# A change to a kernel

A Trainium2 kernel in raw Bass. Each change is traced through the code before it is run; then its result is given, and at the end why.

## The inputs

From the reference program:

~~~python
kernel_name = 'mk_hybrid_d1_jaxref_r8_aa8dd6'
~~~

The reference program's inputs, by name, type and shape:

~~~text
L0_attn_a_x: float32 [4, 1024, 128]
L0_attn_a_gamma: float32 [128]
L0_attn_a_gWi: float32 [128, 128]
L0_attn_a_gWif: float32 [128, 128]
L0_attn_a_gWhf: float32 [128, 128]
L0_attn_a_gbhf: float32 [128]
L0_attn_a_lWi: float32 [2, 128, 128]
L0_attn_a_lWif: float32 [2, 128, 128]
L0_attn_a_lWhf: float32 [2, 128, 128]
L0_attn_a_lbhf: float32 [2, 128]
L0_attn_a_l_init_hidden: float32 [2, 128]
L0_attn_b_Wq: float32 [128, 128]
L0_attn_b_Wk: float32 [128, 128]
L0_attn_b_Wv: float32 [128, 128]
L0_attn_b_Wkl: float32 [128, 128]
L0_attn_b_Wvl: float32 [128, 128]
L0_attn_b_haar_Wk: float32 [4, 8, 8]
L0_attn_b_haar_Wv: float32 [4, 8, 8]
L0_attn_b_haar_scale: float32 [4]
L0_attn_b_Wg: float32 [128, 256]
L0_attn_b_bg: float32 [128]
L0_attn_b_Wgo: float32 [1, 128]
L0_attn_b_bgo: float32 [1]
L0_attn_b_Wo: float32 [128, 128]
L0_attn_b_bo: float32 [128]
L0_ffn_weight: float32 [128, 128]
~~~

## The kernel

This version passes the check below. Parts that the changes do not touch are left out, as marked.

~~~python
from contextlib import ExitStack
import concourse.bass as bass
from concourse import mybir
ALU = mybir.AluOpType
ACT = mybir.ActivationFunctionType
AX = mybir.AxisListType
F32 = mybir.dt.float32
BATCH, TOKENS, D = 4, 1024, 128
TC = 32
CHUNKS = TOKENS // TC
HEADS, DH = 16, 8
E9 = DH + 1
HG = 4
LEVELS = 5
LAG = 2
SCAN_TURNS = CHUNKS + LAG
FRONT = 3
PROJ = 4
ATTN = 5
TAIL = 6
TURNS = CHUNKS + TAIL
SV = BATCH * E9
VW = HEADS * SV
HALF = VW // 2
QW = HEADS * TC
OW = BATCH * HG * E9
NEG = -1.0e30
LN_EPS = 1.0e-5
ROUND = 1.5 * 2.0 ** 23
NORM_FLOOR = 1.0e-24 / D
MATS = ["i1", "f1", "r1", "i2", "f2", "r2", "gi", "gf", "gh", "wk", "wv", "qT", "klT", "vlT", "kT", "vT",
        "g1T", "g2T", "oT", "tern", "go"] + [f"hk{l}" for l in range(4)] + [f"hv{l}" for l in range(4)]
CONSTS = {"ident": 128, "means": LEVELS * 128, "causal": TC, "hmask": HEADS, "bmask": BATCH, "gmask": HG,
          "addmask": 3 * TC, "neghalf": 2, "ones": 128}
def build(nc, ins, out):
    with ExitStack() as ctx:
        def sb(name, shape):
            return ctx.enter_context(nc.sbuf_tensor(name, shape, F32))
        def ps(name, shape=(128, 512)):
            return ctx.enter_context(nc.psum_tensor(name, list(shape), F32))
        sems = {}
        def S(name):
            if name not in sems:
                sems[name] = ctx.enter_context(nc.semaphore(name))
            return sems[name]
        W = sb("W", [128, len(MATS) * 128])
        w = {n: W[:, 128 * k:128 * k + 128] for k, n in enumerate(MATS)}
        C = sb("C", [128, sum(CONSTS.values())])
        c_, at = {}, 0
        for n, k in CONSTS.items():
            c_[n] = C[:, at:at + k]
            at += k
        COLS = sb("COLS", [128, 12])
        ROWS = sb("ROWS", [2, 5 * 128 + 256])
        G1 = sb("G1", [128, 128])
        X = sb("X", [128, CHUNKS, 128])
        xn = sb("xn", [128, 128])
        XNT = sb("XNT", [128, CHUNKS, 128])
        GX = [sb(f"GX{p}", [128, 128]) for p in range(2)]
        HH = [sb(f"HH{p}", [128, TC + 1, 8, 2]) for p in range(2)]
        EF = [sb(f"EF{p}", [128, 8, 2]) for p in range(2)]
        TH = [sb(f"TH{p}", [128, 8, 2]) for p in range(2)]
        NH = [sb(f"NH{p}", [128, TC, 8]) for p in range(2)]
        TN = [sb(f"TN{p}", [128, TC, 8]) for p in range(2)]
        st = sb("st", [128, 6])
        sm = sb("sm", [128, 16])
        xl = sb("xl", [128, 128])
        wtmp = sb("wtmp", [128, 128])
        ws = sb("ws", [128, 18])
        hb = sb("hb", [128, 2])
        WL = sb("WL", [128, 6, BATCH * HG])
        WKL = W[:, 128 * MATS.index("hk0"):128 * MATS.index("hk0") + 512]
        WVL = W[:, 128 * MATS.index("hv0"):128 * MATS.index("hv0") + 512]
        lnb = {n: sb("ln_" + n, [128, 10]) for n in "abd"}
        VE = [sb(f"VE{p}", [128, LEVELS, HEADS, BATCH, E9]) for p in range(2)]
        VEL = [sb(f"VEL{p}", [128, HEADS, BATCH, E9]) for p in range(4)]
        KL = [sb(f"KL{p}", [128, 128]) for p in range(4)]
        KP = [sb(f"KP{p}", [128, 768]) for p in range(2)]
        KR = [sb(f"KR{p}", [128, 640]) for p in range(2)]
        QL = sb("QL", [128, BATCH, HEADS, TC])
        QG = [sb(f"QG{p}", [128, BATCH, HEADS, TC]) for p in range(2)]
        ST = sb("ST", [128, LEVELS, HEADS, BATCH, E9])
        DT = sb("DT", [128, LEVELS, HG * SV])
        qr = sb("qr", [128, 128])
        A = [sb(f"A{p}", [128, HEADS, TC]) for p in range(2)]
        SL, SR = sb("SL", [128, 3, HEADS, TC]), sb("SR", [128, 3, HEADS, TC])
        lmx, nmx = sb("lmx", [128, HEADS]), sb("nmx", [128, HEADS])
        RN, GO = sb("RN", [128, 96]), sb("GO", [128, 96, DH])
        GS, LT, GT, DF, h2s, xts, cd, la, laT, xb, gu, gu2, gt_, sg, ta, m2, mix, x3, ld, ldT = (
            sb(n, [128, 128]) for n in ("GS LT GT DF h2s xts cd la laT xb gu gu2 gt_ sg ta m2 mix x3 ld ldT").split())
        x4 = [sb(f"x4{p}", [128, 128]) for p in range(2)]
        ct = sb("ct", [128, 384])
        XM = sb("XM", [128, 640])
        EX = sb("EX", [128, 768])
        Z = [ps(f"Z{p}") for p in range(2)]
        PB = ps("PB")
        FR = ps("FR")
        RG = [ps(f"RG{p}") for p in range(2)]
        OB = ps("OB", (128, 2, 512))
        PN, PT, PE_ = PB[:, 0:256], PB[:, 256:384], PB[:, 384:512]
        ident, ones = c_["ident"], c_["ones"]
        zv = [Z[p][:, 0:256].rearrange("p (t l b) -> p t l b", l=2, b=4) for p in range(2)]
        pnv = PN.rearrange("p (t l b) -> p t l b", l=2, b=4)
        block = ctx.enter_context(nc.Block())
        def layers(i, j=None):
            return slice(0 if i < CHUNKS else 4, 8 if i >= LAG else 4)
        def turns(eng, body, last=None):
            for i in range(4):
                body(i, i % 2, i)
            with eng.Fori(4, CHUNKS - 3, 2) as i:
                for p in range(2):
                    body(i + p, p, 4)
            for i in range(CHUNKS - 2, TURNS):
                body(i, i % 2, i)
        def weights_vector(v):
            tern = w["tern"]
            v.wait_ge(S("mats"), 16)
            v.scalar_tensor_tensor(out=wtmp[:], in0=tern, scalar=-1.0, in1=tern, op0=ALU.mult, op1=ALU.max).then_inc(S("w1"), 1)
            v.wait_ge(S("w1"), 1)
            v.tensor_reduce(ws[:, 0:1], wtmp[:], AX.X, ALU.add).then_inc(S("w2"), 1)
            for n in ["hk0", "hk1", "hk2", "hk3", "hv0", "hv1", "hv2", "hv3"]:
                blk = w[n].rearrange("p (h e) -> p h e", e=DH)
                v.tensor_tensor(blk, blk, c_["hmask"].rearrange("p (h o) -> p h o", o=1).broadcast_to([128, HEADS, DH]),
                                ALU.mult).then_inc(S("w_blk"), 1)
            v.wait_ge(S("w_tot"), 1)
            v.tensor_scalar(ws[:, 1:2], PE_[:, 0:1], 1.0 / (D * D), LN_EPS, ALU.mult, ALU.max).then_inc(S("w3"), 1)
            v.wait_ge(S("w3"), 1)
            v.reciprocal(ws[:, 2:3], ws[:, 1:2]).then_inc(S("w4"), 1)
            v.wait_ge(S("w4"), 1)
            v.tensor_scalar(wtmp[:], tern, ws[:, 2:3], None, ALU.mult).then_inc(S("w5"), 1)
            v.wait_ge(S("w5"), 1)
            v.tensor_scalar(wtmp[:], wtmp[:], ROUND, None, ALU.add).then_inc(S("w5"), 1)
            v.wait_ge(S("w5"), 2)
            v.tensor_scalar(wtmp[:], wtmp[:], ROUND, None, ALU.subtract).then_inc(S("w5"), 1)
            v.wait_ge(S("w5"), 3)
            v.tensor_scalar(wtmp[:], wtmp[:], 1.0, -1.0, ALU.min, ALU.max).then_inc(S("w5"), 1)
            v.wait_ge(S("w5"), 4)
            v.tensor_scalar(tern, wtmp[:], ws[:, 1:2], None, ALU.mult).then_inc(S("w_tern"), 1)
            hs = COLS[:, 4:8]
            v.tensor_reduce(ws[:, 3:4], hs, AX.X, ALU.max).then_inc(S("w6"), 1)
            v.wait_ge(S("w6"), 1)
            v.tensor_scalar(ws[:, 4:8], hs, ws[:, 3:4], None, ALU.subtract).then_inc(S("w6"), 1)
            v.wait_ge(S("w_exp"), 1)
            v.tensor_reduce(ws[:, 12:13], ws[:, 8:12], AX.X, ALU.add).then_inc(S("w6"), 1)
            v.wait_ge(S("w6"), 3)
            v.reciprocal(ws[:, 13:14], ws[:, 12:13]).then_inc(S("w6"), 1)
            v.wait_ge(S("w6"), 4)
            v.tensor_scalar(ws[:, 14:18], ws[:, 8:12], ws[:, 13:14], None, ALU.mult).then_inc(S("w6"), 1)
            v.memset(WL[:], 1.0).then_inc(S("w6"), 1)
            v.wait_ge(S("w6"), 6)
            for l in range(1, LEVELS):
                v.tensor_scalar(WL[:, l, :], WL[:, l, :], ws[:, 13 + l:14 + l], None, ALU.mult).then_inc(S("w7"), 1)
            v.tensor_scalar(hb[:], COLS[:, 2:4], 0.5, None, ALU.mult).then_inc(S("w7"), 1)
            v.memset(ST[:], 0.0).then_inc(S("st0"), 1)
            for p in range(2):
                v.memset(VE[p][:], 1.0).then_inc(S("w7"), 1)
            for p in range(4):
                v.memset(VEL[p][:], 1.0).then_inc(S("w7"), 1)
            v.wait_ge(S("w7"), 11)
            for t_ in [VE[p][:, l] for p in range(2) for l in range(LEVELS)] + [VEL[p][:] for p in range(4)]:
                v.tensor_tensor(t_, t_, c_["bmask"].rearrange("p (o b q) -> p o b q", o=1, q=1).broadcast_to(
                    [128, HEADS, BATCH, E9]), ALU.mult).then_inc(S("w8"), 1)
        def weights_tensor(pe):
            pe.wait_ge(S("w2"), 1)
            nc.tensor.matmul(PE_[:, 0:1], ones, ws[:, 0:1], start=True, stop=True).then_inc(S("w_tot"), 1)
            pe.wait_ge(S("w_blk"), 8)
            for n in range(4):
                nc.tensor.matmul(FR[:, 128 * n:128 * n + 128], w["wk"], w[f"hk{n}"], start=True, stop=True)
            for n in range(4):
                mm = nc.tensor.matmul(RG[0][:, 128 * n:128 * n + 128], w["wv"], w[f"hv{n}"], start=True, stop=True)
            mm.then_inc(S("w_lev"), 1)
        def weights_scalar(act):
            act.wait_ge(S("w6"), 2)
            nc.scalar.activation(ws[:, 8:12], ws[:, 4:8], ACT.Exp).then_inc(S("w_exp"), 1)
            act.wait_ge(S("w_lev"), 1)
            nc.scalar.copy(WKL, FR[:]).then_inc(S("w_kvl"), 1)
            nc.scalar.copy(WVL, RG[0][:]).then_inc(S("w_kvl"), 1)
        def wk_of(l):
            return w["kT"] if l == 0 else WKL[:, 128 * l - 128:128 * l]
        def wv_of(l):
            return w["vT"] if l == 0 else WVL[:, 128 * l - 128:128 * l]
        def ln_stats(v, c, tag, src, ready):
            v.wait_ge(S("v_init"), 2)
            v.wait_ge(S(ready), c + 1)
            v.bn_stats(lnb[tag][:, 0:6], src).then_inc(S(tag + "_st"), 1)
        def ln_aggregate(v, c, tag):
            v.wait_ge(S(tag + "_st"), c + 1)
            v.sem_inc(S("alone"), 1)
            v.bn_aggr(lnb[tag][:, 6:8], lnb[tag][:, 0:6]).then_inc(S(tag + "_ag"), 1)
        def ln_epsilon(v, c, tag):
            v.wait_ge(S(tag + "_ag"), c + 1)
            v.tensor_scalar(lnb[tag][:, 8:9], lnb[tag][:, 7:8], LN_EPS, None, ALU.add).then_inc(S(tag + "_ve"), 1)
        def ln_root(g, c, tag):
            g.wait_ge(S(tag + "_ve"), c + 1)
            g.tensor_tensor(lnb[tag][:, 9:10], lnb[tag][:, 8:9], c_["neghalf"][:, 0:1], ALU.pow)\
                .then_inc(S(tag + "_rs"), 1)
        def ln_apply(v, c, tag, src, dst, used):
            v.wait_ge(S(tag + "_rs"), c + 1)
            v.wait_ge(S(used), c)
            v.tensor_scalar(dst, src, lnb[tag][:, 6:7], lnb[tag][:, 9:10], ALU.subtract, ALU.mult)\
                .then_inc(S(tag + "_ln"), 1)
        def layers(i):
            return slice(0 if i < CHUNKS else 4, 8 if i >= LAG else 4)
        def scan_tensor(pe, i, p, ii, t):
            if ii or t:
                pe.wait_ge(S("h"), i * TC + t)
            else:
                pe.wait_ge(S("v_init"), 5)
            prev = HH[p][:, t, :, 1] if t else HH[1 - p][:, TC, :, 1]
            for lay in range(2):
                if layers(ii).start <= 4 * lay < layers(ii).stop:
                    for m in range(0, 128, 32):
                        mm = nc.tensor.matmul(Z[p][m:m + 32, 8 * t + 4 * lay:8 * t + 4 * lay + 4],
                                              w[f"r{lay + 1}"][:, m:m + 32], prev[:, 4 * lay:4 * lay + 4],
                                              start=False, stop=False, skip_group_check=True)
            mm.then_inc(S("z"), 1)
        def scan_scalar(act, i, p, ii, t):
            cols = layers(ii)
            act.wait_ge(S("z"), i * TC + t + 1)
            nc.scalar.activation(TH[t % 2][:, cols, 1], Z[p][:, 8 * t + cols.start:8 * t + cols.stop],
                                 ACT.Tanh, scale=0.5).then_inc(S("th"), 1)
        def halves(v, n, hprev, nh, cols):
            v.scalar_tensor_tensor(out=EF[n % 2][:, cols, 0], in0=hprev[:, cols], scalar=-0.5, in1=nh[:, cols],
                                   op0=ALU.mult, op1=ALU.add)
            v.scalar_tensor_tensor(out=EF[n % 2][:, cols, 1], in0=hprev[:, cols], scalar=0.5, in1=nh[:, cols],
                                   op0=ALU.mult, op1=ALU.add).then_inc(S("ef"), 1)
        def scan_vector(v, i, p, ii, t):
            cols = layers(ii)
            flat = lambda a: a.rearrange("p a b -> p (a b)")
            v.wait_ge(S("th"), i * TC + t + 1)
            v.wait_ge(S("ef"), i * TC + t + 1)
            if t == 0 and ii >= LAG + 2:
                v.wait_ge(S("h2"), i - LAG - 1)
            v.tensor_tensor_scan(out=flat(HH[p][:, t + 1, cols, :]), data0=flat(TH[t % 2][:, cols, :]),
                                 data1=flat(EF[t % 2][:, cols, :]), initial=0.0, op0=ALU.mult,
                                 op1=ALU.add).then_inc(S("h"), 1)
            v.wait_ge(S("h"), i * TC + t + 1)
            if t < TC - 1:
                halves(v, t + 1, HH[p][:, t + 1, :, 1], NH[p][:, t + 1, :], cols)
            elif ii < SCAN_TURNS - 1:
                v.wait_ge(S("nh"), i + 2)
                halves(v, 0, HH[p][:, TC, :, 1], NH[1 - p][:, 0, :], layers(ii + 1))
        def norm_stats(v, c):
            v.bn_stats(st[:], X[:, c, :]).then_inc(S("n_st"), 1)
        def norm_aggregate(v, c):
            v.wait_ge(S("n_st"), c + 1)
            v.sem_inc(S("alone"), 1)
            v.bn_aggr(sm[:, 0:2], st[:]).then_inc(S("n_ag"), 1)
        def norm_epsilon(v, c):
            v.wait_ge(S("n_ag"), c + 1)
            v.tensor_scalar(sm[:, 2:3], sm[:, 1:2], LN_EPS, None, ALU.add).then_inc(S("n_ve"), 1)
        def norm_root(g, c):
            g.wait_ge(S("n_ve"), c + 1)
            g.tensor_tensor(sm[:, 3:4], sm[:, 2:3], c_["neghalf"][:, 0:1], ALU.pow).then_inc(S("n_rs"), 1)
        def norm_apply(v, c):
            v.wait_ge(S("n_rs"), c + 1)
            v.tensor_scalar(xl[:], X[:, c, :], sm[:, 0:1], sm[:, 3:4], ALU.subtract, ALU.mult).then_inc(S("n_xl"), 1)
            v.scalar_tensor_tensor(out=sm[:, 4:5], in0=sm[:, 1:2], scalar=sm[:, 3:4], in1=sm[:, 3:4],
                                   op0=ALU.mult, op1=ALU.mult).then_inc(S("n_v2"), 1)
        def norm_floor(v, c):
            v.wait_ge(S("n_v2"), c + 1)
            v.tensor_scalar(sm[:, 5:6], sm[:, 4:5], NORM_FLOOR, None, ALU.max).then_inc(S("n_mx"), 1)
        def norm_root_2(g, c):
            g.wait_ge(S("n_mx"), c + 1)
            g.tensor_tensor(sm[:, 6:7], sm[:, 5:6], c_["neghalf"][:, 0:1], ALU.pow).then_inc(S("n_rn"), 1)
        def norm_rms(v, c):
            v.wait_ge(S("n_rn"), c + 1)
            v.wait_ge(S("n_xl"), c + 1)
            v.wait_ge(S("n_t"), c)
            v.scalar_tensor_tensor(out=xn[:], in0=xl[:], scalar=sm[:, 6:7], in1=G1[:],
                                   op0=ALU.mult, op1=ALU.mult).then_inc(S("n_xn"), 1)
            v.tensor_tensor(X[:, c, :], X[:, c, :], xl[:], ALU.add).then_inc(S("n_r1"), 1)
        def norm_residual(v, c):
            v.wait_ge(S("n_xn"), c + 1)
            v.wait_ge(S("n_r1"), c + 1)
            v.tensor_tensor(X[:, c, :], X[:, c, :], xn[:], ALU.add).then_inc(S("n_r2"), 1)
        def norm_tensor(pe, c, cc):
            pe.wait_ge(S("n_xn"), c + 1)
            if cc >= TAIL + 1:
                pe.wait_ge(S("x4"), c - TAIL)
            nc.tensor.transpose(PT, xn[:], ident).then_inc(S("n_t"), 1)
        def norm_scalar(act, c):
            act.wait_ge(S("n_t"), c + 1)
            nc.scalar.copy(XNT[:, c, :], PT).then_inc(S("n_xt"), 1)
        def bias_tensor(pe, q):
            for k in range(2):
                nc.tensor.matmul(Z[q][:, 128 * k:128 * k + 128], ROWS[0:2, 0:128], ROWS[0:2, 640 + 128 * k:768 + 128 * k],
                                 start=(k == 0), stop=False, skip_group_check=True)
        def scan_input(pe, j, jj, q, lay, cand):
            if lay == 0:
                if jj >= CHUNKS:
                    return
                pe.wait_ge(S("n_xt"), j + 1)
                rhs = XNT[:, j, :].rearrange("p (b t) -> p t b", b=BATCH)
            else:
                if jj < LAG:
                    return
                rhs = HH[q][:, 1:TC + 1, 0:4, 1]
            only = 1 if jj >= CHUNKS else 0
            if cand:
                mm = nc.tensor.matmul(pnv[:, :, lay, :], w[f"i{lay + 1}"], rhs, start=(lay == only), stop=False,
                                      skip_group_check=True)
                if lay == (1 if jj >= LAG else 0):
                    mm.then_inc(S("pre_mm"), 1)
            else:
                nc.tensor.matmul(zv[q][:, :, lay, :], w[f"f{lay + 1}"], rhs, start=False, stop=False,
                                 skip_group_check=True)
        def cand_scalar(act, j, jj, q, step):
            lo = layers(jj)
# ... lines 310 to 319 left out
        def copy_states(g, i, c, p):
            g.wait_ge(S("h"), i * TC)
            g.wait_ge(S("cell_mm"), c)
            g.sem_inc(S("alone_g"), 1)
            g.tensor_copy(h2s[:].rearrange("p (b t) -> p b t", b=BATCH),
                          HH[p][:, 1:TC + 1, 4:8, 1].rearrange("p t b -> p b t")).then_inc(S("h2"), 1)
            g.tensor_copy(xts[:], XNT[:, c, :]).then_inc(S("f_in"), 1)
        def cell_tensor(pe, c):
            pe.wait_ge(S("h2"), c + 1)
            pe.wait_ge(S("f_in"), c + 1)
            pe.wait_ge(S("kr_out"), c - 1 if not isinstance(c, int) or c >= 1 else 0)
            nc.tensor.transpose(FR[:, 256:384], xts[:], ident)
            nc.tensor.matmul(FR[:, 0:128], h2s[:], w["gi"], start=True, stop=True)
            nc.tensor.matmul(FR[:, 128:256], ones[0:1, :], ROWS[0:1, 128:256], start=True, stop=False)
            nc.tensor.matmul(FR[:, 128:256], h2s[:], w["gf"], start=False, stop=False)
            nc.tensor.matmul(FR[:, 128:256], xts[:], w["gh"], start=False, stop=True).then_inc(S("cell_mm"), 1)
        def cell_scalar(act, c):
            act.wait_ge(S("cell_mm"), c + 1)
            act.wait_ge(S("x1"), c)
            nc.scalar.activation(ct[:, 0:128], FR[:, 0:128], ACT.Tanh).then_inc(S("ct1"), 1)
            nc.scalar.activation(ct[:, 256:384], FR[:, 128:256], ACT.Tanh, scale=0.5).then_inc(S("ct2"), 1)
        def cell_scalar_2(act, c):
            act.wait_ge(S("ct1"), c + 1)
            nc.scalar.activation(ct[:, 128:256], ct[:, 0:128], ACT.Tanh).then_inc(S("ct3"), 1)
        def cell_difference(v, c):
            v.wait_ge(S("ct2"), c + 1)
            v.wait_ge(S("ct3"), c + 1)
            v.tensor_tensor(cd[:], ct[:, 128:256], FR[:, 256:384], ALU.subtract).then_inc(S("cd1"), 1)
        def cell_gated(v, c):
            v.wait_ge(S("cd1"), c + 1)
            v.scalar_tensor_tensor(out=cd[:], in0=ct[:, 256:384], scalar=1.0, in1=cd[:], op0=ALU.add,
                                   op1=ALU.mult).then_inc(S("cd2"), 1)
        def cell_residual(v, c):
            v.wait_ge(S("cd2"), c + 1)
            v.scalar_tensor_tensor(out=X[:, c, :], in0=cd[:], scalar=0.5, in1=X[:, c, :], op0=ALU.mult,
                                   op1=ALU.add).then_inc(S("x1"), 1)
        def ffn1_transpose(pe, c):
            pe.wait_ge(S("a_ln"), c + 1)
            pe.wait_ge(S("cd1"), c + 1)
            if not isinstance(c, int) or c >= 1:
                pe.wait_ge(S("phi_a"), c)
            nc.tensor.transpose(FR[:, 256:384], la[:], ident).then_inc(S("t1"), 1)
        def ffn1_scalar(act, c):
            act.wait_ge(S("t1"), c + 1)
            nc.scalar.copy(laT[:], FR[:, 256:384]).then_inc(S("t1_out"), 1)
        def ffn1_tensor(pe, c):
            pe.wait_ge(S("t1_out"), c + 1)
            if not isinstance(c, int) or c >= 1:
                pe.wait_ge(S("gx"), c)
            nc.tensor.matmul(FR[:, 384:512], laT[:], w["tern"], start=True, stop=True).then_inc(S("y1"), 1)
        def ffn1_residual(v, c):
            v.wait_ge(S("y1"), c + 1)
            v.tensor_tensor(X[:, c, :], X[:, c, :], FR[:, 384:512], ALU.add).then_inc(S("x2"), 1)
# ... lines 373 to 383 left out
        def means_scalar(act, c, part):
            if part == 0:
                act.wait_ge(S("xm"), c + 1)
                act.wait_ge(S("pd"), c)
                nc.scalar.copy(XM[:, 0:512], FR[:]).then_inc(S("xm1"), 1)
            else:
                act.wait_ge(S("xm_b"), c + 1)
                nc.scalar.copy(XM[:, 512:640], FR[:, 0:128]).then_inc(S("xm2"), 1)
        def xm_(l):
            return XM[:, 128 * l:128 * l + 128]
# ... lines 394 to 402 left out
        def values_scalar(act, c, k, bs):
            act.wait_ge(S("pc"), c + 1)
            for b in bs:
                a = nc.scalar.activation(VE[k % 2][:, 0:4, :, b, 0:DH].rearrange("p l h e -> p (l h) e"),
                                         FR[:].rearrange("p (m e) -> p m e", e=DH), ACT.Copy,
                                         scale=c_["bmask"][:, b:b + 1])
            if b == BATCH - 1:
                a.then_inc(S("ve3"), 1)
        def queries_tensor(pe, c):
            pe.wait_ge(S("ve3"), c + 1)
            for n, (wt, l) in enumerate([(w["qT"], 0)] + [(wk_of(l), l) for l in range(3)]):
                m = nc.tensor.matmul(FR[:, 128 * n:128 * n + 128], wt, xm_(l), start=True, stop=True)
            m.then_inc(S("pa"), 1)
        def queries_copy(act, c):
            act.wait_ge(S("pa"), c + 1)
            nc.scalar.copy(qr[:], FR[:, 0:128]).then_inc(S("qr"), 1)
# ... lines 419 to 428 left out
        def minimum(v, c, first):
            v.wait_ge(S("qr" if first else "pb"), c + 1)
            if first:
                v.tensor_scalar(EX[:, 0:512], FR[:], 0.0, None, ALU.min).then_inc(S("mna"), 1)
            else:
                v.tensor_scalar(EX[:, 512:768], FR[:, 0:256], 0.0, None, ALU.min).then_inc(S("mnb"), 1)
        def exponential(act, c, first):
            act.wait_ge(S("mna" if first else "mnb"), c + 1)
            part = EX[:, 0:512] if first else EX[:, 512:768]
            nc.scalar.activation(part, part, ACT.Exp).then_inc(S("ea" if first else "eb"), 1)
# ... lines 439 to 458 left out
        def gate_x_tensor(pe, c):
            pe.wait_ge(S("phi_a"), c + 1)
            nc.tensor.matmul(FR[:, 0:128], w["g1T"], xm_(0), start=True, stop=True).then_inc(S("gx_mm"), 1)
        def gate_x_scalar(act, c, cc, k):
            act.wait_ge(S("gx_mm"), c + 1)
            if cc < CHUNKS - 1:
                act.wait_ge(S("t1"), c + 2)
            nc.scalar.copy(GX[k % 2][:], FR[:, 0:128]).then_inc(S("gx"), 1)
        def keys_tensor(pe, c, cc):
            pe.wait_ge(S("gx"), c + 1)
            if cc < CHUNKS - 1:
                pe.wait_ge(S("x2"), c + 2)
            for n, (wt, l) in enumerate([(wk_of(3), 3), (wk_of(4), 4), (w["klT"], 0)]):
                nc.tensor.matmul(FR[:, 128 * n:128 * n + 128], wt, xm_(l), start=True, stop=True)
            nc.tensor.matmul(FR[:, 384:512], xm_(0), w["vlT"], start=True, stop=True).then_inc(S("pb"), 1)
        def expand_values(act, src, dst):
            for b in range(BATCH):
                a = nc.scalar.activation(dst[:, :, b, 0:DH], src.rearrange("p (h e) -> p h e", e=DH), ACT.Copy,
                                         scale=c_["bmask"][:, b:b + 1])
            return a
        def local_scalar(act, c, k):
            act.wait_ge(S("mnb"), c + 1)
            nc.scalar.copy(KL[k][:], FR[:, 256:384]).then_inc(S("kl"), 1)
            expand_values(act, FR[:, 384:512], VEL[k]).then_inc(S("vl"), 1)
# ... lines 483 to 509 left out
        def blocks_of(cc):
            return min(cc, 2) + 1
        def use_of(c, cc, what, n):
            R = blocks_of(cc)
            base = 10 * c - 3 if cc >= 2 else 8 * cc
            first = 1 if cc >= 2 else 0
            off = n if what == "l" else R + (n if n < 2 else n + 1) if what == "s" else R + (2 if n == 0 else 6)
            return base + off, (first + off) % 2
        def take(pe, c, cc, what, n):
            use, bank = use_of(c, cc, what, n)
            if not isinstance(use, int) or use >= 2:
                pe.wait_ge(S("ring_read"), use - 1)
            return RG[bank]
# ... lines 523 to 555 left out
        def ring_ready(v, c, cc, what, n):
            use, bank = use_of(c, cc, what, n)
            v.wait_ge(S("ring_mm"), use + 1)
            return RG[bank]
        def increase_vector(v, c, cc, n):
# ... lines 561 to 563 left out
            L = 3 - n
# ... lines 565 to 578 left out
        def out_of(n):
            return OB[:, n // 3, OW * (n % 3):OW * (n % 3) + OW].rearrange("p (b g e) -> p b g e", b=BATCH, e=E9)
        def past_tensor(pe, c, cc, k, l):
# ... lines 582 to 586 left out
            for b in range(BATCH):
                for i in range(HG):
                    m = nc.tensor.matmul(out_of(l)[TC * i:TC * i + TC, b, :, :], KP[k % 2][:, TC * b:TC * b + TC],
                                         ST[:, l, HG * i:HG * i + HG, b, :], start=l % 3 == 0 and b == 0, stop=False,
                                         skip_group_check=True)
            m.then_inc(S("past"), 1)
        def mask_vector(v, c, cc, l):
            bank = ring_ready(v, c, cc, "s", l)
            if cc >= 1 or l >= 2:
                v.wait_ge(S("av"), 5 * c + l - 1)
            v.tensor_tensor(A[l % 2][:], bank[:].rearrange("p (h t) -> p h t", t=TC),
                            c_["causal"].rearrange("p (o t) -> p o t", o=1).broadcast_to([128, HEADS, TC]),
                            ALU.mult).then_inc(S("ring_read"), 1)
        def own_tensor(pe, c, cc, k, l):
            pe.wait_ge(S("ring_read"), use_of(c, cc, "s", l)[0] + 1)
            pe.wait_ge(S("ve3") if l < 4 else S("ve4"), c + 1)
            for g in range(HG):
                for i in range(HG):
                    m = nc.tensor.matmul(out_of(l)[TC * i:TC * i + TC, :, g, :], A[l % 2][:, HG * i + g, :],
                                         VE[k % 2][:, l, HG * i + g, :, :],
                                         start=l % 3 == 0 and cc == 0 and g == 0, stop=True, skip_group_check=True)
            m.then_inc(S("av"), 1)
        def local_mask(v, c, cc, r):
            bank = ring_ready(v, c, cc, "l", r)
            if r == 0:
                v.wait_ge(S("avl"), c)
            v.tensor_tensor(SL[:, r], bank[:].rearrange("p (h t) -> p h t", t=TC),
                            c_["addmask"][:, TC * r:TC * r + TC].rearrange("p (o t) -> p o t", o=1)
                            .broadcast_to([128, HEADS, TC]), ALU.add).then_inc(S("ring_read"), 1)
        def local_turn(v, c, cc, r):
            flat = lambda a: a.rearrange("p h t -> p (h t)")
            if r == 1:
                v.transpose(flat(SR[:, 1]), ring_ready(v, c, cc, "l", 1)[:]).then_inc(S("ring_read"), 1)
            else:
                v.wait_ge(S("ring_read"), use_of(c, cc, "l", r)[0] + 1)
                v.transpose(flat(SR[:, r]), flat(SL[:, r])).then_inc(S("lt"), 1)
        def local_max(v, c, cc, half):
            R, hs = blocks_of(cc), slice(8 * half, 8 * half + 8)
            if half == 0:
                v.wait_ge(S("lt"), (2 * c - 2 if cc >= 2 else cc) + (2 if cc >= 2 else 1))
                if cc >= 1:
                    v.wait_ge(S("ring_read"), use_of(c, cc, "l", 1)[0] + 1)
            v.tensor_reduce(lmx[:, hs], SR[:, 0:R, hs].rearrange("p r h t -> p h r t"), AX.XY, ALU.max)\
                .then_inc(S("lm"), 1)
        def local_shift(v, c):
            v.wait_ge(S("lm"), 2 * c + 2)
            v.tensor_scalar(nmx[:], lmx[:], -(DH ** -0.5), None, ALU.mult).then_inc(S("nm"), 1)
        def local_exp(act, c, cc, hs):
            if hs[0] == 0:
                act.wait_ge(S("nm"), c + 1)
            for h in hs:
                part = SR[:, 0:blocks_of(cc), h, :]
                a = nc.scalar.activation(part, part, ACT.Exp, scale=DH ** -0.5, bias=nmx[:, h:h + 1])
            if hs[-1] == HEADS - 1:
                a.then_inc(S("lx"), 1)
        def local_back(v, c, cc, r):
            if r == 0:
                v.wait_ge(S("lx"), c + 1)
            m = v.transpose(SL[:, r].rearrange("p h t -> p (h t)"), SR[:, r].rearrange("p h t -> p (h t)"))
            if r == blocks_of(cc) - 1:
                m.then_inc(S("pl"), 1)
        def local_tensor(pe, c, cc, k, r):
            if r == 0:
                pe.wait_ge(S("pl"), c + 1)
                pe.wait_ge(S("vl"), c + 1)
            for g in range(HG):
                for i in range(HG):
                    m = nc.tensor.matmul(out_of(LEVELS)[TC * i:TC * i + TC, :, g, :], SL[:, r, HG * i + g, :],
                                         VEL[(k - r) % 4][:, HG * i + g, :, :], start=False, stop=True,
                                         skip_group_check=True)
            if r == blocks_of(cc) - 1:
                m.then_inc(S("avl"), 1)
# ... lines 659 to 661 left out
            if step == 0:
                v.wait_ge(S("av"), 5 * c + 5)
                v.wait_ge(S("avl"), c + 1)
                v.tensor_scalar(RN[:].rearrange("p (n m) -> p n m", n=2), ob[:, :, :, DH], 1.0e-6, None,
                                ALU.max).then_inc(S("r1"), 1)
            if step == 1:
                v.wait_ge(S("r1"), c + 1)
                v.reciprocal(RN[:], RN[:]).then_inc(S("r2"), 1)
            if step == 2:
                v.wait_ge(S("r2"), c + 1)
                v.tensor_tensor(RN[:], RN[:], WL[:].rearrange("p l m -> p (l m)"), ALU.mult).then_inc(S("r3"), 1)
            if step == 3:
                v.wait_ge(S("r3"), c + 1)
                v.tensor_tensor(GO[:].rearrange("p (n m) e -> p n m e", n=2), ob[:, :, :, 0:DH],
                                RN[:].rearrange("p (n m o) -> p n m o", n=2, o=1)
                                .broadcast_to([128, 2, 3 * BATCH * HG, DH]), ALU.mult).then_inc(S("go"), 1)
        def levels_sum(v, c):
            v.wait_ge(S("go"), c + 1)
            v.tensor_reduce(GS[:], go[:, 0:LEVELS, :].rearrange("p l q -> p q l"), AX.X, ALU.add).then_inc(S("gs"), 1)
        def outputs_turn(v, c):
            v.transpose(LT[:], go[:, LEVELS, :]).then_inc(S("ltr"), 1)
            v.wait_ge(S("gs"), c + 1)
            v.transpose(GT[:], GS[:]).then_inc(S("gtr"), 1)
        def difference(v, c):
            v.wait_ge(S("gtr"), c + 1)
            v.wait_ge(S("ltr"), c + 1)
            v.tensor_tensor(DF[:], LT[:], GT[:], ALU.subtract).then_inc(S("df"), 1)
        def gate_tensor(pe, c, cc):
            pe.wait_ge(S("df"), c + 1)
            pe.wait_ge(S("tn1"), c + TAIL + 1 if cc + TAIL < SCAN_TURNS else SCAN_TURNS)
            nc.tensor.matmul(PE_, w["g2T"], DF[:], start=True, stop=True).then_inc(S("gh"), 1)
        def gate_sum(v, c, p):
            v.wait_ge(S("gh"), c + 1)
            v.tensor_tensor(gu[:], PE_, GX[p][:], ALU.add).then_inc(S("gu"), 1)
        def gate_tanh(act, c):
            act.wait_ge(S("gu"), c + 1)
            nc.scalar.activation(gt_[:], gu[:], ACT.Tanh, scale=0.5, bias=hb[:, 0:1]).then_inc(S("gth"), 1)
        def gate_biased(v, c):
            v.wait_ge(S("gu"), c + 1)
            v.tensor_scalar(gu2[:], gu[:], COLS[:, 2:3], None, ALU.add).then_inc(S("gu2"), 1)
        def gate_silu(v, c):
            v.wait_ge(S("gu2"), c + 1)
            v.wait_ge(S("gth"), c + 1)
            v.scalar_tensor_tensor(out=sg[:], in0=gt_[:], scalar=1.0, in1=gu2[:], op0=ALU.add,
                                   op1=ALU.mult).then_inc(S("sg"), 1)
        def alpha_tensor(pe, c):
            pe.wait_ge(S("sg"), c + 1)
            nc.tensor.matmul(PE_, w["go"], sg[:], start=True, stop=True).then_inc(S("al"), 1)
        def alpha_scalar(act, c):
            act.wait_ge(S("al"), c + 1)
            nc.scalar.activation(ta[:], PE_, ACT.Tanh, scale=0.25, bias=hb[:, 1:2]).then_inc(S("ta"), 1)
        def mix_gated(v, c):
            v.wait_ge(S("ta"), c + 1)
            v.scalar_tensor_tensor(out=m2[:], in0=ta[:], scalar=1.0, in1=DF[:], op0=ALU.add, op1=ALU.mult)\
                .then_inc(S("m2"), 1)
        def mix_sum(v, c):
            v.wait_ge(S("m2"), c + 1)
            v.scalar_tensor_tensor(out=mix[:], in0=m2[:], scalar=0.5, in1=GT[:], op0=ALU.mult, op1=ALU.add)\
                .then_inc(S("mix"), 1)
        def output_tensor(pe, c):
            pe.wait_ge(S("mix"), c + 1)
            nc.tensor.matmul(PE_, ones[0:1, :], ROWS[0:1, 256:384], start=True, stop=False)
            nc.tensor.matmul(PE_, mix[:], w["oT"], start=False, stop=True).then_inc(S("po"), 1)
        def output_residual(v, c):
            v.wait_ge(S("po"), c + 1)
            v.tensor_tensor(x3[:], PE_, X[:, c, :], ALU.add).then_inc(S("x3"), 1)
        def ffn2_transpose(pe, c):
            pe.wait_ge(S("d_ln"), c + 1)
            nc.tensor.transpose(PE_, ld[:], ident).then_inc(S("t2"), 1)
        def ffn2_scalar(act, c):
            act.wait_ge(S("t2"), c + 1)
            nc.scalar.copy(ldT[:], PE_).then_inc(S("t2_out"), 1)
        def ffn2_tensor(pe, c):
            pe.wait_ge(S("t2_out"), c + 1)
            nc.tensor.matmul(PE_, ldT[:], w["tern"], start=True, stop=True).then_inc(S("y2"), 1)
        def ffn2_residual(v, c, k):
            v.wait_ge(S("y2"), c + 1)
            v.wait_ge(S(f"out{k % 2}"), 32 * (c - k % 2) + 16)
            v.tensor_tensor(x4[k % 2][:], PE_, x3[:], ALU.add).then_inc(S("x4"), 1)
        def store(sp, c, k):
            sp.wait_ge(S("x4"), c + 1)
            for b in range(BATCH):
                sp.dma_start(out[b].rearrange("(c t) d -> t c d", t=TC)[:, c, :], x4[k % 2][TC * b:TC * b + TC, :])\
                    .then_inc(S(f"out{k % 2}"), 16)
        FIRST, LAST = 7, CHUNKS - 1
        def turns(eng, body):
            for i in range(FIRST):
                body(i, i % 4, i)
            with eng.Fori(FIRST, LAST - 3, 4) as i:
                for n in range(4):
                    body(i + n, (FIRST + n) % 4, FIRST)
            for i in range(LAST, TURNS):
                body(i, i % 4, i)
        def alive(ii, lag):
            return 0 <= ii - lag < CHUNKS
        @block.tensor
        def _(pe):
            pe.wait_ge(S("consts"), 48)
            for p in range(2):
                pe.wait_ge(S(f"out{p}"), 16)
            pe.wait_ge(S("mats"), 16)
            norm_tensor(pe, 0, 0)
            bias_tensor(pe, 0)
            scan_input(pe, 0, 0, 0, 0, False)
            scan_input(pe, 0, 0, 0, 0, True)
            weights_tensor(pe)
            def turn(i, m, ii):
                p, kp, ka = m % 2, (m - PROJ) % 4, (m - ATTN) % 4
                front, proj, attn, tail = (alive(ii, x) for x in (FRONT, PROJ, ATTN, TAIL))
                f, q, c, e = i - FRONT, i - PROJ, i - ATTN, i - TAIL
                qq, cc, ee = ii - PROJ, ii - ATTN, ii - TAIL
                for t in range(TC):
                    if ii < SCAN_TURNS:
                        scan_tensor(pe, i, p, ii, t)
                    if ii + 1 < CHUNKS and t == 22:
                        norm_tensor(pe, i + 1, ii + 1)
                    if ii + 1 < SCAN_TURNS:
                        if t == 22:
                            bias_tensor(pe, 1 - p)
                        if t == 23:
                            scan_input(pe, i + 1, ii + 1, 1 - p, 1, False)
                        if t == 24:
                            scan_input(pe, i + 1, ii + 1, 1 - p, 0, False)
                        if t == 25:
                            scan_input(pe, i + 1, ii + 1, 1 - p, 0, True)
                            scan_input(pe, i + 1, ii + 1, 1 - p, 1, True)
                    if tail:
                        if t == 3:
                            gate_tensor(pe, e, ee)
                        if t == 7:
                            alpha_tensor(pe, e)
                        if t == 11:
                            output_tensor(pe, e)
                        if t == 18:
                            ffn2_transpose(pe, e)
                        if t == 20:
                            ffn2_tensor(pe, e)
                    if proj and t == 12:
                        gate_x_tensor(pe, q)
                    if front:
                        if t == 0:
                            cell_tensor(pe, f)
                        if t == 12:
                            ffn1_transpose(pe, f)
                        if t == 14:
                            ffn1_tensor(pe, f)
                        if t == 23:
                            means_tensor(pe, f, 0)
                        if t == 25:
                            means_tensor(pe, f, 1)
                    if proj:
                        if t == 4:
                            values_tensor(pe, q, qq)
                        if t == 7:
                            queries_tensor(pe, q)
                        if t == 16:
                            keys_tensor(pe, q, qq)
                        if t == 20:
                            rows_tensor(pe, q, qq, kp, 0)
                        if t == 28:
                            rows_tensor(pe, q, qq, kp, 1)
                    if attn:
                        R = blocks_of(cc)
                        if t in (1, 2, 5) and (1, 2, 5).index(t) < R:
                            local_scores(pe, c, cc, ka, (1, 2, 5).index(t))
                        if t in (3, 8, 12, 15, 19):
                            past_tensor(pe, c, cc, ka, (3, 8, 12, 15, 19).index(t))
                        if t in (6, 9, 14, 18, 22):
                            level_scores(pe, c, cc, ka, (6, 9, 14, 18, 22).index(t))
                        if t in (10, 13, 17, 21, 25):
                            own_tensor(pe, c, cc, ka, (10, 13, 17, 21, 25).index(t))
                        if t in (11, 24):
                            increase_tensor(pe, c, cc, ka, (11, 24).index(t))
                        if t in (26, 27, 28) and t - 26 < R:
                            local_tensor(pe, c, cc, ka, t - 26)
            turns(pe, turn)
        @block.scalar
        def _(act):
            act.wait_ge(S("v_init"), 2)
            norm_scalar(act, 0)
            for n in range(3):
                cand_scalar(act, 0, 0, 0, n)
            weights_scalar(act)
            def turn(i, m, ii):
                p, kp = m % 2, (m - PROJ) % 4
                front, proj, attn, tail = (alive(ii, x) for x in (FRONT, PROJ, ATTN, TAIL))
                f, q, c, e = i - FRONT, i - PROJ, i - ATTN, i - TAIL
                cc = ii - ATTN
                for t in range(TC):
                    if ii < SCAN_TURNS:
                        scan_scalar(act, i, p, ii, t)
                    if ii + 1 < CHUNKS and t == 23:
                        norm_scalar(act, i + 1)
                    if ii + 1 < SCAN_TURNS and t in (27, 28, 29):
                        cand_scalar(act, i + 1, ii + 1, 1 - p, t - 27)
                    if tail:
                        if t == 5:
                            gate_tanh(act, e)
                        if t == 8:
                            alpha_scalar(act, e)
                        if t == 19:
                            ffn2_scalar(act, e)
                    if proj and t == 13:
                        gate_x_scalar(act, q, ii - PROJ, kp)
                    if front:
                        if t == 1:
                            cell_scalar(act, f)
                        if t == 2:
                            cell_scalar_2(act, f)
                        if t == 13:
                            ffn1_scalar(act, f)
                        if t == 24:
                            means_scalar(act, f, 0)
                        if t == 26:
                            means_scalar(act, f, 1)
                    if proj:
                        if t in (5, 6):
                            values_scalar(act, q, kp, (2 * t - 10, 2 * t - 9))
                        if t == 8:
                            queries_copy(act, q)
                        if t in (8, 9, 10, 11):
                            queries_expand(act, q, ii - PROJ, range(4 * t - 32, 4 * t - 28))
                        if t == 9:
                            exponential(act, q, True)
                        if t == 17:
                            local_scalar(act, q, kp)
                        if t == 18:
                            exponential(act, q, False)
                        if t in (21, 22):
                            rows_scalar(act, q, kp, t - 21)
                        if t == 29:
                            rows_scalar(act, q, kp, 2)
                    if attn and t in (15, 16, 17, 18):
                        local_exp(act, c, cc, range(4 * t - 60, 4 * t - 56))
            turns(act, turn)
        @block.vector
        def _(v):
            for p in range(2):
                v.memset(TH[p][:], 0.0).then_inc(S("v_init"), 1)
            v.wait_ge(S("consts"), 48)
            for p in range(2):
                v.wait_ge(S(f"out{p}"), 16)
            for l in range(2):
                v.tensor_scalar(HH[1][:, TC, 4 * l:4 * l + 4, 1], ones[:, 0:4], COLS[:, l:l + 1], None,
                                ALU.mult).then_inc(S("v_init"), 1)
            v.tensor_scalar(G1[:], G1[:], 1.0, None, ALU.add).then_inc(S("v_init"), 1)
            v.wait_ge(S("x_in"), 64)
            norm_stats(v, 0)
            norm_aggregate(v, 0)
            norm_epsilon(v, 0)
            norm_apply(v, 0)
            norm_floor(v, 0)
            v.wait_ge(S("v_init"), 5)
            norm_rms(v, 0)
            norm_residual(v, 0)
            v.wait_ge(S("nh"), 1)
            halves(v, 0, HH[1][:, TC, :, 1], NH[0][:, 0, :], slice(0, 4))
            weights_vector(v)
            def turn(i, m, ii):
                p, kp, ke = m % 2, (m - PROJ) % 4, (m - TAIL) % 4
                front, proj, attn, tail = (alive(ii, x) for x in (FRONT, PROJ, ATTN, TAIL))
                f, q, c, e = i - FRONT, i - PROJ, i - ATTN, i - TAIL
                cc = ii - ATTN
                for t in range(TC):
                    if ii < SCAN_TURNS:
                        scan_vector(v, i, p, ii, t)
                    if ii + 1 < CHUNKS:
                        if t == 1:
                            norm_stats(v, i + 1)
                        if t == 2:
                            norm_aggregate(v, i + 1)
                        if t == 3:
                            norm_epsilon(v, i + 1)
                        if t == 5:
                            norm_apply(v, i + 1)
                        if t == 7:
                            norm_floor(v, i + 1)
                        if t == 11:
                            norm_rms(v, i + 1)
                        if t == 13:
                            norm_residual(v, i + 1)
                    if tail:
                        if t == 0:
                            levels_sum(v, e)
                        if t == 1:
                            outputs_turn(v, e)
                        if t == 2:
                            difference(v, e)
                        if t == 4:
                            gate_sum(v, e, ke % 2)
                        if t == 5:
                            gate_biased(v, e)
                        if t == 6:
                            gate_silu(v, e)
                        if t == 9:
                            mix_gated(v, e)
                        if t == 10:
                            mix_sum(v, e)
                        if t == 12:
                            output_residual(v, e)
                        if t == 13:
                            ln_stats(v, e, "d", x3[:], "x3")
                        if t == 14:
                            ln_aggregate(v, e, "d")
                        if t == 15:
                            ln_epsilon(v, e, "d")
                        if t == 17:
                            ln_apply(v, e, "d", x3[:], ld[:], "t2")
                        if t == 21:
                            ffn2_residual(v, e, ke)
                    if front:
                        if t == 3:
                            cell_difference(v, f)
                        if t == 4:
                            cell_gated(v, f)
                        if t == 5:
                            cell_residual(v, f)
                        if t == 6:
                            ln_stats(v, f, "a", X[:, f, :], "x1")
                        if t == 7:
                            ln_aggregate(v, f, "a")
                        if t == 8:
                            ln_epsilon(v, f, "a")
                        if t == 11:
# ... lines 986 to 996 left out
                    if proj:
# ... lines 998 to 1001 left out
                        if t == 17:
                            minimum(v, q, False)
                        if t == 19:
                            features(v, q, kp, False)
                    if attn:
                        R = blocks_of(cc)
# ... lines 1008 to 1031 left out
        def _(g):
            g.wait_ge(S("consts"), 48)
            norm_root(g, 0)
            norm_root_2(g, 0)
            def turn(i, m, ii):
                p, kp = m % 2, (m - PROJ) % 4
                front, proj, attn, tail = (alive(ii, x) for x in (FRONT, PROJ, ATTN, TAIL))
                f, q, c, e = i - FRONT, i - PROJ, i - ATTN, i - TAIL
                cc = ii - ATTN
                if attn and cc >= 1 or tail:
                    g.wait_ge(S("st"), 8 * c)
                if front:
                    copy_states(g, i, f, 1 - p)
                if ii + 1 < CHUNKS:
                    norm_root(g, i + 1)
                    norm_root_2(g, i + 1)
                if front:
                    ln_root(g, f, "a")
                if proj:
                    queries_pool(g, q, kp, (0, 1, 2, 3))
                if tail:
                    ln_root(g, e, "d")
                if front:
                    ln_root(g, f, "b")
                if attn:
                    if front:
                        g.wait_ge(S("b_rs"), f + 1)
                    else:
                        g.wait_ge(S("d_rs"), e + 1)
                    for n in range(2):
                        state_pool(g, c, cc, n)
            turns(g, turn)
        @block.sync
        def _(sp):
            sp.dma_start(C[:], ins["consts"]).then_inc(S("consts"), 16)
            for b in range(BATCH):
                sp.dma_start(X[TC * b:TC * b + TC, :, :],
                             ins["x"][b].rearrange("(c t) d -> t c d", t=TC)).then_inc(S("x_in"), 16)
            sp.dma_start(G1[:], ins["gamma_rows"]).then_inc(S("consts"), 16)
            sp.dma_start(COLS[:], ins["cols"]).then_inc(S("consts"), 16)
            sp.dma_start(ROWS[0:1, :], ins["rows"][0:1, :]).then_inc(S("out0"), 16)
            sp.dma_start(ROWS[1:2, :], ins["rows"][1:2, :]).then_inc(S("out1"), 16)
            sp.dma_start(W[:], ins["mats"]).then_inc(S("mats"), 16)
            def turn(i, m, ii):
                if alive(ii, TAIL):
                    store(sp, i - TAIL, (m - TAIL) % 4)
            turns(sp, turn)
            for p in range(2):
                sp.wait_ge(S(f"out{p}"), 32 * CHUNKS + 16)
def kernel(**inputs):
# ... lines 1082 to 1085 left out
    A, B_ = "L0_attn_a_", "L0_attn_b_"
# ... lines 1087 to 1099 left out
    cols = np.concatenate([a[A + "l_init_hidden"].T, a[B_ + "bg"].reshape(D, 1),
                           np.broadcast_to(a[B_ + "bgo"].reshape(1, 1), (D, 1)),
                           np.broadcast_to(a[B_ + "haar_scale"].reshape(1, 4), (D, 4)),
                           np.zeros((D, 4), np.float32)], axis=1)
    rows = np.zeros((2, 5 * 128 + 256), np.float32)
    rows[0:2, 0:128] = a[A + "lbhf"]
    rows[0, 128:256] = a[A + "gbhf"]
    rows[0, 256:384] = a[B_ + "bo"]
    rows[:, 640:896] = np.tile(np.repeat(np.eye(2, dtype=np.float32), BATCH, axis=1), (1, TC))
    s, t = np.arange(TC)[:, None], np.arange(TC)[None, :]
    means = np.zeros((128, LEVELS, 128), np.float32)
    for l in range(LEVELS):
        size = 2 ** l
# ... lines 1113 to 1115 left out
    causal = np.tile((s <= t).astype(np.float32), (BATCH, 1))
    add = np.concatenate([np.where(s <= t, 0.0, NEG), np.zeros((TC, TC)), np.where(s > t, 0.0, NEG)], axis=1)
    consts = np.concatenate([np.eye(128), means.reshape(128, -1), causal,
                             np.repeat(np.eye(HEADS), DH, axis=0), np.repeat(np.eye(BATCH), TC, axis=0),
                             np.tile(np.repeat(np.eye(HG), DH, axis=0), (HG, 1)),
                             np.tile(add, (BATCH, 1)), np.full((128, 2), -0.5), np.ones((128, 128))],
                            axis=1).astype(np.float32)
    arrays = {"x": a[A + "x"], "gamma_rows": np.ascontiguousarray(np.broadcast_to(a[A + "gamma"][None], (128, D))),
              "cols": np.ascontiguousarray(cols), "rows": rows, "mats": mats, "consts": np.ascontiguousarray(consts)}
    nc = bacc.Bacc("TRN2", target_bir_lowering=False, num_devices=1)
    ins = {n: nc.dram_tensor("in_" + n, v.shape, mybir.dt.from_np(v.dtype), kind="ExternalInput").ap()
           for n, v in arrays.items()}
    out = nc.dram_tensor("out_0", (BATCH, TOKENS, D), F32, kind="ExternalOutput").ap()
# ... lines 1129 to 1132 left out
~~~

## The check

Each version is built for the chip and then run in the instruction-level simulator with its race detector on. The run must end, and the outputs must be finite and agree with the reference within bounds. A version can fail by a data race, a semaphore race, a deadlock, NaN or inf, wrong values, a read of memory that it has not written, or a refusal by the build. The simulator fills memory that was never written with NaN and refuses most reads of bytes that still belong to an earlier tile.

## Change 1, to the kernel above

~~~diff
--- before.py
+++ after.py
@@ -82,6 +82,8 @@
         ST = sb("ST", [128, LEVELS, HEADS, BATCH, E9])
         DT = sb("DT", [128, LEVELS, HG * SV])
         qr = sb("qr", [128, 128])
+        WARM_COLS = 64
+        zeros = ctx.enter_context(nc.sbuf_tensor("zeros", [128, 128], mybir.dt.bfloat16))
         A = [sb(f"A{p}", [128, HEADS, TC]) for p in range(2)]
         SL, SR = sb("SL", [128, 3, HEADS, TC]), sb("SR", [128, 3, HEADS, TC])
         lmx, nmx = sb("lmx", [128, HEADS]), sb("nmx", [128, HEADS])
@@ -214,6 +216,10 @@
                                               w[f"r{lay + 1}"][:, m:m + 32], prev[:, 4 * lay:4 * lay + 4],
                                               start=False, stop=False, skip_group_check=True)
             mm.then_inc(S("z"), 1)
+        def keep_warm(pe, p, n):
+            for _ in range(n):
+                nc.tensor.matmul(Z[1 - p][:, 256:256 + WARM_COLS], zeros[:, 0:128], zeros[:, 0:WARM_COLS], start=True,
+                                 stop=True, skip_group_check=True)
         def scan_scalar(act, i, p, ii, t):
             cols = layers(ii)
             act.wait_ge(S("z"), i * TC + t + 1)
@@ -743,6 +749,7 @@
             for b in range(BATCH):
                 sp.dma_start(out[b].rearrange("(c t) d -> t c d", t=TC)[:, c, :], x4[k % 2][TC * b:TC * b + TC, :])\
                     .then_inc(S(f"out{k % 2}"), 16)
+        WARM = [8] * TC
         FIRST, LAST = 7, CHUNKS - 1
         def turns(eng, body):
             for i in range(FIRST):
@@ -765,6 +772,7 @@
             scan_input(pe, 0, 0, 0, 0, False)
             scan_input(pe, 0, 0, 0, 0, True)
             weights_tensor(pe)
+            pe.wait_ge(S("zeros"), 1)
             def turn(i, m, ii):
                 p, kp, ka = m % 2, (m - PROJ) % 4, (m - ATTN) % 4
                 front, proj, attn, tail = (alive(ii, x) for x in (FRONT, PROJ, ATTN, TAIL))
@@ -773,6 +781,7 @@
                 for t in range(TC):
                     if ii < SCAN_TURNS:
                         scan_tensor(pe, i, p, ii, t)
+                    keep_warm(pe, p, WARM[t])
                     if ii + 1 < CHUNKS and t == 22:
                         norm_tensor(pe, i + 1, ii + 1)
                     if ii + 1 < SCAN_TURNS:
@@ -898,6 +907,7 @@
         def _(v):
             for p in range(2):
                 v.memset(TH[p][:], 0.0).then_inc(S("v_init"), 1)
+            v.memset(zeros[:], 0.0).then_inc(S("zeros"), 1)
             v.wait_ge(S("consts"), 48)
             for p in range(2):
                 v.wait_ge(S(f"out{p}"), 16)
~~~

### Trace

1. Hunks in order.
 - Hunk 1 adds `WARM_COLS = 64` and SBUF `zeros` [128,128] bf16, 256 bytes per partition.
 - Hunk 2 adds `keep_warm`: n matmuls from `zeros` into `Z[1 - p][:, 256:320]`, each `start=True, stop=True`, no increment.
 - Hunk 3 sets `WARM = [8] * TC`.
 - Hunk 4 adds `pe.wait_ge(S("zeros"), 1)` after `weights_tensor`.
 - Hunk 5 calls `keep_warm(pe, p, WARM[t])` after `scan_tensor`, outside its `if`, for all turns 0 to 37.
 - Hunk 6 adds the `zeros` memset, incrementing semaphore `zeros`.

2. Space. The fp32 tensors add to 47806 words, 191224 bytes per partition; with 256 more, 191480, under about 208 KiB (212992). PSUM is unchanged: Z 2, PB, FR, RG 2, OB 2, eight banks. This closes.

3. Is `zeros` written before it is read? The vector memset increments on completion, before any vector wait; PE waits for 1 before turn 0. Nothing else increments that semaphore or writes `zeros`. The wait cannot hang.

4. Operands. Both are bf16, K=128, M=128, N=64; the fp32 output spans columns 256:320 of a 512-column bank. The shape is legal and no columns used by `zv` (0:256) are overlapped by data.

5. What does `start=True` do to the rest of that bank? The Trainium skill's PSUM page states that `first_mm` clears the written bits of the whole 2 KiB bank in every quadrant written, leaving data. M=128 covers all four quadrants, so all bits of Z[1-p] outside 256:320 become clear after each warm matmul. Is anything live there?

6. Turn 0, p=0, warm target Z[1]. Up to t=22 nothing is staged in Z[1]. At t=22 the order is scan, eight warm matmuls, then `bias_tensor(pe, 1)`: `start=(k == 0)` over 0:128, then 128:256 without start. Bits of 0:256 are set and the bias is present.
 - t=23: eight warm matmuls clear those bits. `scan_input(..., 1, False)` returns since jj=1 < LAG.
 - t=24: the warm matmuls clear again, then `scan_input(..., 0, False)` writes the layer 0 columns with `start=False`. The bits are clear, so it overwrites: the bias is lost. Bits of those columns become set.
 - t=25 to t=31: warm matmuls clear them again. The candidate inputs of t=25 go to PN, another bank.

7. Turn 1, p=1, t=0. `scan_tensor` writes `Z[1][m:m+32, 0:4]` with `start=False`. No start-less matmul reset the bits since turn 0 t=31, so it overwrites the staged input product. `scan_scalar` then takes tanh of the recurrent product alone. The same holds for each t, since each t has its own columns and turn 1 warms Z[0] only.

8. Middle turn i=10, p=0: Z[1] is staged at t=22 to 24 for turn 11. Layer 1 inputs at t=23 overwrite the bias, layer 0 inputs at t=24 do so too, and turn 11 overwrites both. The last staging, turn 32 for turn 33, fails alike. Does program order rescue this? PE matmuls start and complete in program order, so the sequence above is fixed on every schedule.

9. Do the results matter? TH feeds `tensor_tensor_scan`, hence HH, h2s, `cell_tensor`, X and the output. Tanh of finite data is finite, so no NaN follows from this. The forget gate without bias and input differs plainly from the reference.

10. Could the added writes collide with ACT reads of Z? For turns 1 to 33, `scan_tensor` at t=0 waits `h >= i * TC`; that increment follows the vector's wait on `th`, so the previous bank's final read is finished. Turn 0 has no reader of Z[1]. Those turns are ordered.

11. Turn 34 has no `scan_tensor` because SCAN_TURNS=34. Its t=0 warm matmuls, p=0, write Z[1]. The last read of Z[1] is `scan_scalar` of turn 33 t=31, columns 252:256. After PE's matmul of that step, PE issues eight warm matmuls to Z[0] and goes straight to Z[1], with `gate_tensor`'s and `cell_tensor`'s waits coming later. Nothing orders that pair; the bytes differ but bank and quadrants are equal. This is a possible bank conflict, one place near the end, with about eight short matmuls of slack before it.

12. Deadlock: warm matmuls neither wait nor increment, so the counts of `z`, `h` and `th` stand. Left-out parts (`cand_scalar`, `means_tensor` and others) do not alter the Z sequence traced, which is wholly printed.

13. Ranking. The bit clearing damages every scan turn from 1 on, on every schedule, giving finite wrong gates. The turn 34 bank conflict depends on bank-level detection or timing and comes second as a forecast, though a strict race detector might report it. The expected failure is wrong values.

Verdict before the run: it gives wrong values (chance of passing: 3 in 100).

### Result

The version failed with a data race.

~~~text
PsumBankConflict: PSUM bank conflict (core 0): Activation READ(Z1) and the earlier PE WRITE(Z1) both use PSUM bank 1, partitions 0-31, and nothing orders them: the earlier instruction is PE instruction #25558 and engine Activation is only synchronized with PE instructions through #25542.
Prior Instruction I-10828 :  PE Matmult out=[dt.float32@Z1_set+256:[[512, 128], [1, 64]]] in=[dt.bfloat16@zeros_set:[[128, 128], [1, 64]], dt.bfloat16@zeros_set:[[128, 128], [1, 128]]] start_tensor_calc=True stop_tensor_calc=True tile_size=(128, 128) tile_position=(0, 0) 
Current Instruction I-14999 : ACT Activation wait:S[z]>=1088 out=[dt.float32@TH1_set+9:[[16, 128], [2, 4]]] in=[dt.float32@Z1_set+252:[[512, 128], [1, 4]], 0, 0.5, 0] func=ActivationFunctionType.Tanh  update:S[th]++1
Prior Instruction Traceback:
  File 
~~~

## Trying a fix

Step 11 found this: `S[z]>=1088` and Z1+252 mark turn 33's last tanh, synchronized through #25542; Z1+256 is turn 34's warm write, #25558. The repair can supply Activation-to-PE order there through `th`, and must keep the staged written bits that steps 5 to 8 found cleared.

~~~diff
--- before.py
+++ after.py
@@ -217,7 +217,9 @@
                                               start=False, stop=False, skip_group_check=True)
             mm.then_inc(S("z"), 1)
-        def keep_warm(pe, p, n):
+        def keep_warm(pe, p, ii, t, n):
+            if ii == SCAN_TURNS and t == 0:
+                pe.wait_ge(S("th"), SCAN_TURNS * TC)
             for _ in range(n):
-                nc.tensor.matmul(Z[1 - p][:, 256:256 + WARM_COLS], zeros[:, 0:128], zeros[:, 0:WARM_COLS], start=True,
+                nc.tensor.matmul(Z[1 - p][:, 256:256 + WARM_COLS], zeros[:, 0:128], zeros[:, 0:WARM_COLS], start=t <= 22,
                                  stop=True, skip_group_check=True)
         def scan_scalar(act, i, p, ii, t):
@@ -782,5 +784,5 @@
                     if ii < SCAN_TURNS:
                         scan_tensor(pe, i, p, ii, t)
-                    keep_warm(pe, p, WARM[t])
+                    keep_warm(pe, p, ii, t, WARM[t])
                     if ii + 1 < CHUNKS and t == 22:
                         norm_tensor(pe, i + 1, ii + 1)
~~~

The wait for `th` at 34 * 32 = 1088 puts the last tanh before turn 34's warm writes. It needs only turn 33's work, so no cycle arises. Through t=22 nothing is staged when a warm matmul starts a group; `bias_tensor` then clears the bank, and later warm matmuls leave its bits alone. They overwrite or accumulate zeros in unread columns. The main remaining risk is a left-out user of Z or another bank-order rule. Chance of passing: 91 in 100.

The patched version passed the check.

The run confirms that the message is gone and the outputs agree; the patched version was not run on a chip. Both faults are cured, but the `start=t <= 22` hunk was not tested alone. "`bias_tensor` then clears the bank" is false for turns 33 to 37, which have no `bias_tensor`; nothing is staged there either. Given up is the overlap of PE's turn 34 work with the last tanh. The printed code shows no further place to mend.

## Why change 1 failed

The deciding rule is the Trainium skill's PSUM page: two engines must be kept apart per bank and quadrant, whatever the columns. Before the change, `scan_tensor`'s wait on `h` guarded each reuse of a Z bank, and nothing wrote Z after the scan turns. The second fault's rule is also there: `first_mm` clears written bits over the bank, so a later start-less write overwrites staged sums.

On a chip, overlapping accesses raise a collision error and can corrupt the read. Whether these two overlap in time is not run, but nothing prevents it.

The trace in hindsight. Step 11 found the exact pair. Step 13 went wrong by ranking it behind the cleared bits and saying it "depends on bank-level detection or timing". The check runs with its race detector on, and that the pair is unordered in one bank is certain from the code whatever the timing. It also stops the run, while wrong values are seen only when outputs are compared. Step 12 says more than the page shows when it calls the Z sequence wholly printed: the body of `cand_scalar` and other lines are left out, so that no left-out line uses Z is assumed.

Step 10's ordering argument holds and still protects turns 1 to 33 of the patched version.

The second fault, steps 5 to 8, follows from the printed `start=True` and the skill's statement on `first_mm`. The failing run shows nothing about it, since it stopped on the conflict. The patched version does not have it: from t=23 on its warm matmuls do not start a group, so the staged columns keep their bits.

To carry over. When filler matmuls are added to a bank that another engine reads or writes, check each turn in which the guarded neighbour is skipped for a surviving wait. An unordered pair of two engines on the same bank and quadrant should be forecast ahead of wrong values, since the race detector reports it before outputs are compared.
